# Widening the first key half straight from PSUM in the score-key path, with the wait tables and reader assignment adjusted to match

A Trainium2 kernel in raw Bass, reviewed for correctness before it was run.

## The reference

~~~python
import numpy as np
import jax
import jax.numpy as jnp
def _softmax(x, axis=-1):
    return jax.nn.softmax(x, axis=axis)
def _gelu(x):
    return jax.nn.gelu(x, approximate=True)
def _silu(x):
    return jax.nn.silu(x)
def _sigmoid(x):
    return jax.nn.sigmoid(x)
def _layernorm(x, axis=-1, eps=1e-05):
    m = jnp.mean(x, axis=axis, keepdims=True)
    v = jnp.var(x, axis=axis, keepdims=True)
    return (x - m) / jnp.sqrt(v + eps)
def _scatter_add(tgt, idx, src, axis=0):
    return tgt.at[idx].add(src)
def _segment_sum(src, seg, n):
    return jax.ops.segment_sum(src, seg, n)
kernel_name = 'mk_xattn_ffn_d1_seqx_r8_2c07eb'
def setup_inputs(seed: int=0):
    np.random.seed(seed)
    _w = jnp.asarray
    def _rec_inputs():
        import jax
        import jax.numpy as jnp
        _rk = jax.random.key(seed)
        x = 7.22e-05 + 1 * jax.random.normal(jax.random.fold_in(_rk, 1), (16, 56, 256), jnp.float32)
        _lenS = 56 - jax.random.randint(jax.random.fold_in(_rk, 7), (16,), 0, max(1, 56 // 4) + 1, jnp.int32)
        _lenS2 = 1500 - jax.random.randint(jax.random.fold_in(_rk, 8), (16,), 0, max(1, 1500 // 4) + 1, jnp.int32)
        _ctx_512P = jax.random.normal(jax.random.fold_in(_rk, 11), (16, 16, 64), jnp.float32)
        _ctx_512c = jax.random.dirichlet(jax.random.fold_in(_rk, 511), 0.3 * jnp.ones((16,), jnp.float32), (16, 1500))
        _ctx_512t = jnp.einsum('bsk,bkd->bsd', _ctx_512c, _ctx_512P)
        _ctx_512t = _ctx_512t * jax.lax.rsqrt(jnp.mean(jnp.square(_ctx_512t)) + 1e-12) * 0.953939
        ctx_512 = -0.000514642 + 1.00011 * (_ctx_512t + 0.3 * jax.random.normal(jax.random.fold_in(_rk, 611), (16, 1500, 64), jnp.float32))
        return (x, ctx_512)
    x, ctx_512 = _rec_inputs()
    def _L0_xattn_setup():
        import jax, jax.numpy as jnp
        import numpy as np
        B, S, H, NH, L = (2, 256, 256, 16, 64)
        HD = H // NH
        key = jax.random.key(seed)
        k1, k2, k3, k4, k5 = jax.random.split(key, 5)
        scale = 0.02
        return {'q': jax.random.normal(k1, (B, S, H), dtype=jnp.float32), 'latent_kv': jax.random.normal(k2, (B, S, L), dtype=jnp.float32), 'Wq': jax.random.normal(k3, (H, H), dtype=jnp.float32) * scale, 'Wkv_expand': jax.random.normal(k4, (2 * H, L), dtype=jnp.float32) * scale, 'Wout': jax.random.normal(k5, (H, H), dtype=jnp.float32) * scale}
    _L0_xattn_all = _L0_xattn_setup()
    _L0_xattn_in = {k: v for k, v in _L0_xattn_all.items() if k in ('Wq', 'Wkv_expand', 'Wout')}
    del _L0_xattn_all
    def _L0_ffn_setup():
        import jax, jax.numpy as jnp
        import numpy as np
        EPS = 1e-05
        def _quant_weight(w):
            scale = jnp.mean(jnp.abs(w)) + EPS
            wq = jnp.clip(jnp.round(w / scale), -1.0, 1.0)
            return (wq, scale)
        def _quant_act(x):
            s = jnp.max(jnp.abs(x), axis=-1, keepdims=True) / 127.0 + EPS
            xq = jnp.clip(jnp.round(x / s), -128.0, 127.0)
            return (xq, s)
        def _qlinear(x, w):
            wq, ws = _quant_weight(w)
            xq, xs = _quant_act(x)
            y = jnp.einsum('bsi,oi->bso', xq, wq)
            return y * xs * ws
        key = jax.random.key(seed)
        k1, k2, k3, k4 = jax.random.split(key, 4)
        H, I = (256, 1024)
        x = jax.random.normal(k1, (4, 512, H), dtype=jnp.float32)
        w_gate = jax.random.normal(k2, (I, H), dtype=jnp.float32) * (1.0 / np.sqrt(H))
        w_up = jax.random.normal(k3, (I, H), dtype=jnp.float32) * (1.0 / np.sqrt(H))
        w_down = jax.random.normal(k4, (H, I), dtype=jnp.float32) * (1.0 / np.sqrt(I))
        return {'x': x, 'w_gate': w_gate, 'w_up': w_up, 'w_down': w_down}
    _L0_ffn_all = _L0_ffn_setup()
    _L0_ffn_in = {k: v for k, v in _L0_ffn_all.items() if k in ('w_gate', 'w_up', 'w_down')}
    del _L0_ffn_all
    return {'x': x, 'ctx_512': ctx_512, 'L0_xattn_Wq': _L0_xattn_in['Wq'], 'L0_xattn_Wkv_expand': _L0_xattn_in['Wkv_expand'], 'L0_xattn_Wout': _L0_xattn_in['Wout'], 'L0_ffn_w_gate': _L0_ffn_in['w_gate'], 'L0_ffn_w_up': _L0_ffn_in['w_up'], 'L0_ffn_w_down': _L0_ffn_in['w_down']}
def reference(x, ctx_512, L0_xattn_Wq, L0_xattn_Wkv_expand, L0_xattn_Wout, L0_ffn_w_gate, L0_ffn_w_up, L0_ffn_w_down):
    import jax
    import jax.numpy as jnp
    def _L0_xattn_ref(q, latent_kv, Wq, Wkv_expand, Wout):
        import jax, jax.numpy as jnp
        import numpy as np
        B, S, H, NH, L = (2, 256, 256, 16, 64)
        HD = H // NH
        b, sq, _ = q.shape
        sk = latent_kv.shape[1]
        qp = q @ Wq.T
        kv = latent_kv @ Wkv_expand.T
        k, v = jnp.split(kv, 2, axis=-1)
        qh = qp.reshape(b, sq, NH, HD).transpose(0, 2, 1, 3)
        kh = k.reshape(b, sk, NH, HD).transpose(0, 2, 1, 3)
        vh = v.reshape(b, sk, NH, HD).transpose(0, 2, 1, 3)
        inv_sqrt_d = 1.0 / jnp.sqrt(jnp.float32(HD))
        scores = jnp.einsum('bhqd,bhkd->bhqk', qh, kh) * inv_sqrt_d
        causal = jnp.tril(jnp.ones((sq, sk), dtype=bool))
        scores = jnp.where(causal, scores, jnp.finfo(scores.dtype).min)
        attn = jax.nn.softmax(scores, axis=-1)
        out = jnp.einsum('bhqk,bhkd->bhqd', attn, vh)
        out = out.transpose(0, 2, 1, 3).reshape(b, sq, H)
        return out @ Wout.T
    def _L0_ffn_ref(x, w_gate, w_up, w_down):
        import jax, jax.numpy as jnp
        import numpy as np
        EPS = 1e-05
        def _quant_weight(w):
            scale = jnp.mean(jnp.abs(w)) + EPS
            wq = jnp.clip(jnp.round(w / scale), -1.0, 1.0)
            return (wq, scale)
        def _quant_act(x):
            s = jnp.max(jnp.abs(x), axis=-1, keepdims=True) / 127.0 + EPS
            xq = jnp.clip(jnp.round(x / s), -128.0, 127.0)
            return (xq, s)
        def _qlinear(x, w):
            wq, ws = _quant_weight(w)
            xq, xs = _quant_act(x)
            y = jnp.einsum('bsi,oi->bso', xq, wq)
            return y * xs * ws
        gate = jax.nn.silu(_qlinear(x, w_gate))
        up = _qlinear(x, w_up)
        return _qlinear(gate * up, w_down)
    x = x + _L0_xattn_ref(_layernorm(x, axis=-1), ctx_512, L0_xattn_Wq, L0_xattn_Wkv_expand, L0_xattn_Wout)
    x = x + _L0_ffn_ref(_layernorm(x, axis=-1), L0_ffn_w_gate, L0_ffn_w_up, L0_ffn_w_down)
    return x
_drawn_inputs = setup_inputs
def setup_inputs(seed=0):
    import zlib
    import numpy as np
    out = dict(_drawn_inputs(seed))
    spreads = {}
    factors = {'L0_xattn_Wq': 62.609}
    for name, (base, spread) in spreads.items():
        noise = np.random.default_rng([zlib.crc32(name.encode()), seed]).standard_normal(out[name].shape)
        drawn = base * np.exp(spread * noise) if base else spread * noise
        out[name] = jnp.asarray(drawn.astype(out[name].dtype))
    for name, factor in factors.items():
        out[name] = (out[name] * factor).astype(out[name].dtype)
    return out
~~~

## The kernel before

This version passed the check below.

Parts that the change does not touch are left out, as marked.

~~~python
from contextlib import ExitStack
from concourse import mybir
F32, BF16, F16 = mybir.dt.float32, mybir.dt.bfloat16, mybir.dt.float16
ALU = mybir.AluOpType
ACT = mybir.ActivationFunctionType
AX_X = mybir.AxisListType.X
P = 128
EPS = 1e-5
NEG = -3.0e38
MAGIC = 1.5 * 2.0 ** 23
CODED = MAGIC + 0x4600
NT_SLOT0 = 8
GU0 = NT_SLOT0
HT0 = GU0 + 2
DN0 = HT0 + 1
OP_SLOTS = [3, 4, 5, 6, 7, 8, 9]
AMAX_SLOTS = [4, 5, 6, 7, 8, 10, 11]
XQ_SLOTS = [5, 6, 7, 8, 10, 12, 13]
LN1_SLOTS = {-1: [1, 2], 0: [3], 1: [4], 2: [5], 3: [6]}
ABS_SLOTS = {(1, 'vector'): [0], (2, 'scalar'): [1], (3, 'scalar'): [2]}
MEAN_SLOTS = [2, 3, 4]
ROUND_SLOTS = [3, 3, 4, 4, 5, 5]
SIGN_SLOTS = [4, 4, 5, 5, 6, 6]
WARM_PRODUCTS = 9
WARM_MORE = {('wkvT', 1): 3, ('ctxT', 0): 1}
X_PARTS = [(0, 1), (1, 3), (3, 7)]
SYNC_LOADS = ['x0', 'ctx0', 'ctx1', 'x1', 'x2', 'f0', 'wo0', 'f1', 'f2']
ACT_LOADS = ['wkv0', 'ctx2', 'ctx3', 'wq0', 'tables']
K_FIRST, K_REST, K_ALL = (0, 1), (1, 4), (0, 4)
MISC_JOBS = {-1: [('wkvT', 0), ('wkvT', 1), ('ctxT', 0), ('wqT', 0), ('k', 0, K_FIRST, (0, 1)), ('xT', 0), ('q', 0, 1),
                  ('ctxT', 1)],
             0: [('k', 0, K_REST, (0,)), ('k', 1, K_ALL, (0,)), ('k', 0, K_REST, (1,)), ('k', 1, K_ALL, (1,)),
                 ('xT', 1), ('q', 1, 2), ('v', 0), ('v', 2)],
             1: [('xT', 2), ('xT', 3), ('q', 2, 4)],
             2: [('v', 1), ('v', 3)],
             3: [('woT', 0), ('xT', 4), ('xT', 5), ('q', 4, 6)],
             4: [('xT', 6)],
             5: [('q', 6, 8)]}
VECTOR_READS = [('wkvT', 1), ('ctxT', 0), ('k', 0, K_FIRST, (0, 1)), ('k', 0, K_REST, (1,)), ('k', 1, K_ALL, (1,)), ('xT', 1)]
SUB_BEHIND = {0: 2, 1: 2}
KEY_GROUPS = [[(1, 2), (2, 4)], [(0, 2), (2, 4)]]
WIDENINGS = {0: [(0, 0, 0), (0, 1, 0), (0, 0, 1), (0, 1, 1)],
             2: [(1, 0, 0), (1, 1, 0)],
             3: [(1, 0, 1), (1, 1, 1)]}
ROUNDER = [('gpsimd', 'gpsimd'), ('gpsimd', 'gpsimd'), ('gpsimd', 'gpsimd'), ('gpsimd', 'gpsimd'), ('gpsimd', 'gpsimd'),
           ('gpsimd', 'gpsimd'), ('vector', 'gpsimd')]
FINISHER = ['gpsimd', 'gpsimd', 'gpsimd', 'gpsimd', 'gpsimd', 'vector', 'vector']
def xattn_ffn(nc, x, ctx_512, wq, wkv, wout, w_gate, w_up, w_down, out):
    B, S, C = x.shape
    L = ctx_512.shape[2]
    I = w_gate.shape[0]
    HD = 16
    R = 3
    NB = 4
    NH = C // HD
    T = B * S
    NT = T // P
    HALVES = C // P
    NP = B // 2
    PJ = NP // 2
    Q = 64
    RH = Q // HD
    HV = HD + 1
    CT = 2 * 2 * S
    KT = PJ * 2 * S
    VB = 4
    NC8 = I // P
    GC = 512
    NG = I // GC
    HC = GC // P
    WN = I * C
    WF = WN // P
    PIECE = 1024
    NPIECE = WF // PIECE
    SCALE = float(HD) ** -0.5
    assert T % P == 0 and S <= Q and HALVES == 2 and NG == 2 and KT <= 512 and NT == 7 and L == Q and NP == GU0
    SLOTS = DN0 + NT
    OP_AT = {s: t for t, s in enumerate(OP_SLOTS)}
    AMAX_AT = {s: t for t, s in enumerate(AMAX_SLOTS)}
    for slots in (OP_SLOTS, AMAX_SLOTS, MEAN_SLOTS, ROUND_SLOTS, SIGN_SLOTS):
        assert slots == sorted(slots)
    assert len(OP_AT) == len(AMAX_AT) == NT
    DV = 1
    assert [t for s in sorted(LN1_SLOTS) for t in LN1_SLOTS[s]] == list(range(DV, NT)) and max(LN1_SLOTS) <= OP_SLOTS[0]
    K_JOBS = [job for s in sorted(MISC_JOBS) for job in MISC_JOBS[s] if job[0] == "k"]
    Q_JOBS = [job for s in sorted(MISC_JOBS) for job in MISC_JOBS[s] if job[0] == "q"]
    misc = {s: list(MISC_JOBS.get(s, [])) for s in range(-1, SLOTS)}
    for w in range(3):
        misc[MEAN_SLOTS[w]] += [("mean", w)]
    for t in range(NT):
        misc[XQ_SLOTS[t]] += [("xqT", t)]
    def ht_halves(t):
        return [("ht", t, 0), ("ht", t, 1)] if t == NT - 1 else [("ht", t, None)]
    misc_no = {job: n for n, job in enumerate(misc[-1])}
    for s in range(SLOTS):
# ... lines 96 to 102 left out
        for job in at_jobs + tr_jobs + misc[s] + op_jobs + pv_jobs + at_last + ht_jobs + dn_jobs:
            misc_no[job] = len(misc_no)
    def reader(job):
        return "vector" if job in VECTOR_READS else "scalar"
    with ExitStack() as ctx:
        def sb(name, shape, dt=F32):
            return ctx.enter_context(nc.sbuf_tensor(name, shape, dt))
        def sem(name):
            return ctx.enter_context(nc.semaphore(name))
# ... lines 112 to 118 left out
        xnT = sb("xnT", [P, HALVES, T])
        wqT = sb("wqT", [P, HALVES, C])
        woT = sb("woT", [P, HALVES, C])
        wkvT = sb("wkvT", [P, 2 * C])
        ctxT = sb("ctxT", [P, KT + Q - S])
        kT = sb("kT", [P, 2, HALVES, KT])
        k_wide = sb("k_wide", [P, 2, HALVES, RH, KT])
        qT = sb("qT", [P, HALVES, B, Q])
        v_wide = sb("v_wide", [P, B, NH // 2, 2 * HV])
# ... lines 128 to 136 left out
        causal = sb("causal", [P, S], BF16)
        head_mask = sb("head_mask", [P, 2 * RH])
        parity_mask = sb("parity_mask", [P, 2])
        minus_half = sb("minus_half", [P, 2])
# ... lines 141 to 163 left out
        hT = sb("hT", [P, 2, NC8, P], BF16)
        o_sb = k_wide[:, 0, 0, :, :].rearrange("p h k -> p (h k)").rearrange("p (t c) -> p t c", t=NT)
        g_sb = wf_sb[:, 0, :].rearrange("p (n i) -> p n i", n=2)
        h_int = wf_sb[:, 1, :].rearrange("p (n c i) -> p n c i", n=2, c=NG)
        SC = ctx.enter_context(nc.psum_tensor("sc", [P, 4, 512], F32))
        MI = [ctx.enter_context(nc.psum_tensor(f"bank{i}", [P, 512], F32)) for i in range(NB)]
# ... lines 170 to 183 left out
        veps_first, rstd_first, xn_first = sem("veps_first"), sem("rstd_first"), sem("xn_first")
        kw_ready = [[sem(f"kw_ready{c}{g}") for g in range(len(KEY_GROUPS[c]))] for c in range(2)]
        misc_written = sem("misc_written")
        misc_read = [sem(f"misc_read{i}") for i in range(NB)]
# ... lines 188 to 202 left out
        def rounded(t, c):
            e = ROUNDER[t][c]
            return hint_ready[e, c], sum(ROUNDER[i][c] == e for i in range(t + 1))
        def wait_read(eng, *jobs):
            for bank in range(NB):
                counts = [misc_no[j] // NB + 1 for j in jobs if misc_no[j] % NB == bank]
                if counts:
                    eng.wait_ge(misc_read[bank], max(counts))
        def misc_read_at(job):
            return misc_read[misc_no[job] % NB], misc_no[job] // NB + 1
# ... lines 213 to 216 left out
        CONSTS = ["ident", "minus_half", "head_mask", "sel", "causal", "ident_h"]
        def const(eng, name):
            eng.wait_ge(const_ready, CONSTS.index(name) + 1)
        def x_part(t):
            return next(i for i, (a, b) in enumerate(X_PARTS) if a <= t < b)
        def widen(eng, ops, c, hf, g):
            j0, j1 = KEY_GROUPS[c][g]
            cols = slice(2 * S * j0, 2 * S * j1)
            n = 2 * S * (j1 - j0)
            const(eng, "head_mask")
            wait_read(eng, *[job for job in K_JOBS if job[1] == c and job[2][0] <= j0 < job[2][1] and hf in job[3]])
            ops.tensor_tensor(k_wide[:, c, hf, :, cols], kT[:, c, hf, None, cols].to_broadcast([P, RH, n]),
                              head_mask[:, 0:RH, None].to_broadcast([P, RH, n]),
                              ALU.mult).then_inc(kw_ready[c][g], 1)
        x_v = x.rearrange("b s c -> (b s) c").rearrange("(t p) c -> p t c", p=P)
        out_v = out.rearrange("b s c -> (b s) c").rearrange("(t p) c -> p t c", p=P)
        def round_h(eng, ops, engine, t, c):
            if ROUNDER[t][c] != engine:
                return
            eng.wait_ge(r_ready, t + 1)
            if t >= 2:
                eng.wait_ge(misc_written, misc_no[("ht", t - 2, None)] + 1)
            ops.tensor_scalar(h_int[:, t % 2, c, :], h_sb[:, t % 3, GC * c:GC * c + GC], r_tok[:, 1, t:t + 1], CODED,
                              ALU.mult, ALU.add).then_inc(hint_ready[engine, c], 1)
        block = ctx.enter_context(nc.Block())
        def load(eng, name):
            kind, i = (name[:-1], int(name[-1])) if name[-1].isdigit() else (name, 0)
            if kind == "x":
                a, b = X_PARTS[i]
                eng.dma_start(x_sb[:, a:b, :], x_v[:, a:b, :]).then_inc(x_in[i], 16)
            elif kind == "ctx":
                eng.dma_start(ctx_sb[S // 2 * i:S // 2 * i + S // 2, :, :],
                              ctx_512[i::4, 0:S, :].rearrange("b (k e) l -> k b (e l)", e=2)).then_inc(ctx_in, 16)
            elif kind == "wkv":
                eng.dma_start(wkv_sb[:, :, :], wkv.rearrange("(p o) c -> p o c", o=4)).then_inc(wkv_in, 16)
            elif kind == "wq":
                eng.dma_start(wq_sb[:, :, :], wq.rearrange("(o p) c -> p o c", p=P)).then_inc(wq_in, 16)
            elif kind == "wo":
                eng.dma_start(wo_sb[:, :, :], wout.rearrange("(o p) c -> p o c", p=P)).then_inc(wo_in, 16)
            else:
                w = (w_gate, w_up, w_down)[i]
                eng.dma_start(wf_sb[:, i, :].rearrange("p (a c) -> p a c", c=w.shape[1]),
                              w.rearrange("(a p) c -> p a c", p=P)).then_inc(wf_in[i], 16)
        def read_misc(eng, copy, job):
            n = misc_no[job]
            kind, i = job[0], job[1]
            bank = MI[n % NB]
            eng.wait_ge(misc_written, n + 1)
            if kind == "wkvT":
                last = copy(wkvT[:, :].rearrange("l (p o) -> l o p", o=4)[:, 2 * i:2 * i + 2, :],
                            bank[:, 0:2 * P].rearrange("l (o p) -> l o p", o=2))
            elif kind == "ctxT":
                last = copy(ctxT[:, KT // 2 * i:KT // 2 * i + KT // 2].rearrange("l (k e) -> l e k", e=2),
                            bank[:, 0:KT // 2].rearrange("l (e k) -> l e k", e=2))
            elif kind == "k" and job[2] == K_FIRST:
                const(eng, "head_mask")
                for hf in job[3]:
                    last = nc.vector.tensor_tensor(k_wide[:, i, hf, :, 0:2 * S],
                                                   bank[:, None, 2 * S * hf:2 * S * hf + 2 * S].to_broadcast([P, RH, 2 * S]),
                                                   head_mask[:, 0:RH, None].to_broadcast([P, RH, 2 * S]), ALU.mult)
            elif kind == "k":
                (j0, j1), hfs = job[2:]
                width = 2 * S * (j1 - j0)
                last = copy(kT[:, i, hfs[0]:hfs[-1] + 1, 2 * S * j0:2 * S * j1],
                            bank[:, 0:len(hfs) * width].rearrange("p (i k) -> p i k", i=len(hfs)))
            elif kind in ("wqT", "woT"):
                last = copy((wqT if kind == "wqT" else woT)[:, :, :],
                            bank[:, :].rearrange("p (i o) -> p i o", i=HALVES))
            elif kind == "xT":
                last = copy(xnT[:, :, P * i:P * i + P], bank[:, 0:C].rearrange("p (i o) -> p i o", i=HALVES))
            elif kind == "q":
                p0, p1 = job[1:]
                last = copy(qT[:, :, 2 * p0:2 * p1, 0:S],
                            bank[:, 0:2 * CT * (p1 - p0) // 2].rearrange("p (i b q) -> p i b q", i=HALVES, q=S), scale=SCALE)
            elif kind == "v":
                eng.wait_ge(pads_ready, 1)
                for par in range(2):
                    last = copy(v_wide[:, VB * i:VB * i + VB, :, HV * par:HV * par + HD],
                                bank[:, :].rearrange("p (b h d) -> p b h d", b=VB, d=HD),
                                scale=parity_mask[:, par:par + 1])
            elif kind == "mean":
                last = copy(w_scale[:, i:i + 1], bank[:, 0:1], bias=EPS)
            elif kind == "tr":
                if i >= 2:
                    eng.wait_ge(misc_written, misc_no[("pv", i - 2)] + 1)
                n0 = 4 * 2 * S * job[2]
                last = nc.scalar.activation(pT[:, i % 2, n0:n0 + 4 * 2 * S].rearrange("p (m b q) -> p m b q", m=4, b=2),
                                            bank[:, :].rearrange("p (m b q) -> p m b q", m=4, b=2)[:, :, :, 0:S], ACT.Exp)
            elif kind == "aT":
                last = copy(attnT[:, :, 2 * S * i:2 * S * i + 2 * S].rearrange("p i (b q) -> p i b q", b=2),
                            bank[:, 0:C].rearrange("p (i b q) -> p i b q", i=HALVES, b=2)[:, :, :, 0:S])
            elif kind == "xqT":
                codes = bank[:, :].bitcast(F16)[:, 0:C].rearrange("p (i o) -> p i o", i=HALVES)
                last = copy(xqT[:, i, :, :], codes, scale=256.0, bias=-1536.0)
            elif kind == "ht":
                if i >= 2:
                    eng.wait_ge(misc_written, misc_no[("dn", i - 2)] + 1)
                c0, c1 = (0, NC8) if job[2] is None else (HC * job[2], HC * job[2] + HC)
                codes = bank[:, :].bitcast(F16)[:, 0:P * (c1 - c0)]
                last = copy(hT[:, i % 2, c0:c1, :], codes.rearrange("p (c q) -> p c q", q=P), scale=256.0, bias=-1536.0)
            last.then_inc(misc_read[n % NB], 1)
        @block.sync
        def _(sp):
            for name in SYNC_LOADS:
                load(sp, name)
# ... lines 322 to 331 left out
        def _(pool):
# ... lines 333 to 345 left out
            done(nc.gpsimd.memset(minus_half[:, :], -0.5))
            link(nc.gpsimd.memset(head_mask[:, :], 1.0))
            link(nc.gpsimd.affine_select(out=head_mask[:, :], in_=head_mask[:, :], compare_op=ALU.is_ge, fill=0.0,
                                         base=0, pattern=[[-HD, 2 * RH]], channel_multiplier=1))
            link(nc.gpsimd.affine_select(out=head_mask[:, :], in_=head_mask[:, :], compare_op=ALU.is_ge, fill=0.0,
                                         base=HD - 1, pattern=[[HD, 2 * RH]], channel_multiplier=-1))
            done(nc.gpsimd.tensor_tensor(head_mask[:, 0:RH], head_mask[:, 0:RH], head_mask[:, RH:2 * RH], ALU.add))
            link(nc.gpsimd.memset(sel[:, :], 0.0))
            link(diagonal(sel[:, :], 0, Q))
# ... lines 355 to 358 left out
            done(nc.gpsimd.affine_select(out=causal[Q:, :], in_=causal[Q:, :], compare_op=ALU.is_ge, fill=NEG,
                                         base=0, pattern=[[-1, S]], channel_multiplier=1))
            const(pool, "causal")
            link(nc.gpsimd.memset(ident_h[:, :], 0.0))
            done(diagonal(ident_h[:, :], 0, P))
            def moments_to_factors(i):
                pool.wait_ge(mv_ready, i + 1)
                nc.gpsimd.tensor_scalar(veps[:, i:i + 1], mv[:, i:i + 1, 1], 1.0, EPS,
                                        ALU.mult, ALU.add).then_inc(veps_ready, 1)
                nc.gpsimd.tensor_scalar(negm[:, i:i + 1], mv[:, i:i + 1, 0], -1.0, 1.0,
                                        ALU.mult, ALU.mult).then_inc(negm_ready, 1)
            def power(i):
                pool.wait_ge(veps_ready, i + 1 - DV)
                nc.gpsimd.tensor_tensor(rstd[:, i:i + 1], veps[:, i:i + 1], minus_half[:, 0:1],
                                        ALU.pow).then_inc(rstd_ready, 1)
            def normalise(i, t, dst, ready):
                pool.wait_ge(negm_ready, i + 1 - DV)
                pool.wait_ge(rstd_ready, i + 1 - DV)
                nc.gpsimd.tensor_scalar(dst, x_sb[:, t, :], negm[:, i:i + 1], rstd[:, i:i + 1],
                                        ALU.add, ALU.mult).then_inc(ready, 1)
            def first_layer_norm(s):
                for t in LN1_SLOTS.get(s, []):
                    moments_to_factors(t)
                    power(t)
                    if t >= 4:
                        pool.wait_ge(misc_written, misc_no[("xT", t - 4)] + 1)
                    normalise(t, t, xn_sb[:, t % 4, :], xn_ready)
            for t in range(DV):
# ... lines 387 to 390 left out
            def widen_k(s):
                for c, hf, g in WIDENINGS.get(s, []):
                    widen(pool, nc.gpsimd, c, hf, g)
            def second_variance(s):
                if s in OP_AT:
# ... lines 396 to 406 left out
            def round_tokens(s):
                if s in AMAX_AT:
# ... lines 409 to 412 left out
                    nc.gpsimd.tensor_scalar(y_int[:, t % 2, :], y_sb[:, t % 2, :], r_tok[:, 0, t:t + 1], CODED,
                                            ALU.mult, ALU.add).then_inc(yint_ready, 1)
            def round_weights(s):
                for i in range(3 * NPIECE):
# ... lines 417 to 449 left out
        def _(act):
            def load_tables(function):
                nc.scalar.activation(table_out[:, :], table_in[:, :], function)
            for name in ACT_LOADS:
# ... lines 454 to 456 left out
                else:
                    load(act, name)
            def copy(dst, src, scale=1.0, bias=0.0):
                return nc.scalar.activation(dst, src, ACT.Copy, scale=scale, bias=bias)
            for job in misc[-1]:
# ... lines 462 to 490 left out
            def silu_gate(s, c):
                t = s - GU0
                if 0 <= t < NT:
# ... lines 494 to 498 left out
                    nc.scalar.activation(g_sb[:, t % 2, GC * c:GC * c + GC], SC[:, j % 4, :], ACT.Silu,
                                         scale=s_out[:, 0, t:t + 1]).then_inc(silu_ready, 1)
            def read_gated(s):
                if 0 <= s - HT0 < NT:
                    read_misc(act, copy, ht_halves(s - HT0)[0])
            def scale_down_product(s):
                t = s - DN0
                if 0 <= t < NT and FINISHER[t] != "vector":
# ... lines 507 to 509 left out
                    nc.scalar.activation(o_sb[:, t, :], MI[n % NB][:, 0:C], ACT.Copy,
                                         scale=s_out[:, 2, t:t + 1]).then_inc(misc_read[n % NB], 1)
            for s in range(NT_SLOT0):
                read_attention(s - 2)
# ... lines 514 to 529 left out
        def _(dve):
            def copy(dst, src, scale=None, bias=None):
                if bias is not None:
                    return nc.vector.tensor_scalar(dst, src, 1.0 if scale is None else scale, bias, ALU.mult, ALU.add)
# ... lines 534 to 558 left out
            for t in range(DV):
                ln1_moments(t, t + 1)
                dve.wait_ge(mv_ready, t + 1)
                nc.vector.tensor_scalar(veps[:, t:t + 1], mv[:, t, 1:2], 1.0, EPS,
                                        ALU.mult, ALU.add).then_inc(veps_first, 1)
            for t in range(DV):
                dve.wait_ge(rstd_first, t + 1)
                nc.vector.tensor_scalar(xn_sb[:, t, :], x_sb[:, t, :], mv[:, t, 0:1], rstd[:, t:t + 1],
                                        ALU.subtract, ALU.mult).then_inc(xn_first, 1)
            for job in misc[-1]:
                if reader(job) == "vector":
# ... lines 570 to 599 left out
            def divide_by_sums(u):
                if 0 <= u < NP:
                    n = misc_no[("pv", u)]
                    sums = MI[n % NB][:, 0:NH * HV].rearrange("p (h d) -> p h d", h=NH)
                    dve.wait_ge(misc_written, n + 1)
                    nc.vector.reciprocal(rden[:, u % 2, :, None], sums[:, :, HD:HV]).then_inc(rden_ready, 1)
                    dve.wait_ge(rden_ready, u + 1)
                    if u >= 2:
                        dve.wait_ge(misc_written, misc_no[("aT", u - 2)] + 1)
                    nc.vector.tensor_tensor(attn[:, u % 2, :].rearrange("p (h d) -> p h d", h=NH), sums[:, :, 0:HD],
                                            rden[:, u % 2, :, None].to_broadcast([P, NH, HD]),
                                            ALU.mult).then_inc(misc_read[n % NB], 1)
            def first_moments(s):
                for t in LN1_SLOTS.get(s, []):
# ... lines 614 to 637 left out
            def token_scales(s):
                if s in AMAX_AT:
                    t = AMAX_AT[s]
                    dve.wait_ge(y_amax_ready, t + 1)
                    nc.vector.tensor_scalar(s_tok[:, 0, t:t + 1], amax[:, 0, t:t + 1], 1.0 / 127.0, EPS,
                                            ALU.mult, ALU.add).then_inc(y_scale_ready, 1)
            def invert_token_scales(s):
                if s in AMAX_AT:
# ... lines 646 to 648 left out
            def gate_up_scales(s):
                if s in AMAX_AT:
# ... lines 651 to 653 left out
                    nc.vector.tensor_tensor(s_out[:, 0:2, t], w_scale[:, 0:2], s_tok[:, 0, t:t + 1].to_broadcast([P, 2]),
                                            ALU.mult).then_inc(gu_scale_ready, 1)
            def invert_weight_scale(s):
                for w in range(3):
# ... lines 658 to 660 left out
            def gate_times_up(s, c):
                t = s - GU0
                if 0 <= t < NT:
# ... lines 664 to 669 left out
                    nc.vector.scalar_tensor_tensor(h_sb[:, t % 3, cols], SC[:, j % 4, :], s_out[:, 1, t:t + 1],
                                                   g_sb[:, t % 2, cols], ALU.mult, ALU.mult).then_inc(h_ready, 1)
            def gated_maxima(s):
                t = s - GU0
# ... lines 674 to 677 left out
            def gated_scales(s):
                t = s - GU0
                if 0 <= t < NT:
                    dve.wait_ge(h_amax_ready, t + 1)
                    nc.vector.tensor_scalar(s_tok[:, 1, t:t + 1], amax[:, 1, t:t + 1], 1.0 / 127.0, EPS,
                                            ALU.mult, ALU.add).then_inc(h_scale_ready, 1)
            def invert_gated_scales(s):
                t = s - GU0
                if 0 <= t < NT:
# ... lines 687 to 689 left out
                    nc.vector.tensor_tensor(s_out[:, 2, t:t + 1], s_tok[:, 1, t:t + 1], w_scale[:, 2:3],
                                            ALU.mult).then_inc(dn_scale_ready, 1)
            def round_gated(s, c):
                t = s - GU0
# ... lines 694 to 698 left out
            def add_down_product(s):
                t = s - DN0
                if 0 <= t < NT:
# ... lines 702 to 706 left out
                    nc.vector.scalar_tensor_tensor(o_sb[:, t, :], MI[n % NB][:, 0:C], s_out[:, 2, t:t + 1],
                                                   x_sb[:, t, :], ALU.mult, ALU.add).then_inc(misc_read[n % NB], 1)
            for s in range(NT_SLOT0):
                divide_by_sums(s - 2)
# ... lines 711 to 713 left out
                subtract_maxima(s)
                read_misc_banks(s, SUB_BEHIND.get(s, 0), None)
                first_moments(s)
                sum_magnitudes(s)
# ... lines 718 to 724 left out
            for s in range(NT_SLOT0, SLOTS):
# ... lines 726 to 733 left out
                second_moments(s)
                read_misc_banks(s, 0, None)
                if s == NT_SLOT0:
                    divide_by_sums(s - 1)
# ... lines 738 to 747 left out
        def _(pe):
# ... lines 749 to 755 left out
            def write_values(i):
                jobs = [("v", i), ("v", i + 2)]
                assert misc_no[jobs[1]] == misc_no[jobs[0]] + 1
                wait_read(pe, ("wkvT", 0), ("wkvT", 1), ("ctxT", 0), ("ctxT", 1))
                pe.wait_ge(pads_ready, 1)
                both = [take_bank(job) for job in jobs]
                wv = wkvT[:, C:2 * C].rearrange("l (h e d) -> l e h d", e=2, d=HD)
                for b in range(VB):
                    c0 = S * (VB * i + b)
                    for half in range(2):
                        rows = slice(Q * half, Q * half + Q)
                        for par in range(2):
                            last = mm(both[half][Q * par:Q * par + Q, P * b:P * b + P], ctxT[rows, c0:c0 + Q],
                                      wv[rows, par, :, :], start=True, stop=True)
                            if b == VB - 1 and par == 1:
                                last.then_inc(misc_written, 1)
            def write_misc(job):
# ... lines 773 to 777 left out
                bank = take_bank(job)
                if kind == "wkvT":
                    const(pe, "ident")
                    pe.wait_ge(wkv_in, 16)
                    for o in range(2):
                        for c in range(2):
                            last = mm(bank[Q * c:Q * c + Q, P * o:P * o + P], wkv_sb[:, 2 * i + o, :], ident[:, :],
                                      start=True, stop=True)
                elif kind == "ctxT":
                    pe.wait_ge(ctx_in, 64)
                    for e in range(2):
                        for c in range(2):
                            last = mm(bank[Q * c:Q * c + Q, 2 * S * e:2 * S * e + 2 * S],
                                      ctx_sb[:, 2 * c + i, L * e:L * e + L], ident[0:2 * S, 0:2 * S], start=True, stop=True)
                elif kind == "k":
                    rows = slice(Q * i, Q * i + Q)
                    (j0, j1), hfs = job[2:]
                    n = 2 * S * (j1 - j0)
                    wait_read(pe, ("wkvT", 0), ("wkvT", 1), ("ctxT", 0), *[("ctxT", 1)] * (j1 > 2))
                    for k, hf in enumerate(hfs):
                        last = mm(bank[:, n * k:n * k + n], wkvT[rows, P * hf:P * hf + P],
                                  ctxT[rows, 2 * S * j0:2 * S * j1], start=True, stop=True)
                elif kind in ("wqT", "woT"):
                    pe.wait_ge(wq_in if kind == "wqT" else wo_in, 16)
                    w = wq_sb if kind == "wqT" else wo_sb
                    for a in range(HALVES):
                        for o in range(HALVES):
                            last = nc.tensor.transpose(bank[:, C * a + P * o:C * a + P * o + P],
                                                       w[:, o, P * a:P * a + P], ident[:, :])
                elif kind == "xT":
                    if i < DV:
                        pe.wait_ge(xn_first, i + 1)
                    else:
                        pe.wait_ge(xn_ready, i + 1 - DV)
                    for a in range(HALVES):
                        last = nc.tensor.transpose(bank[:, P * a:P * a + P], xn_sb[:, i % 4, P * a:P * a + P],
                                                   ident[:, :])
                elif kind == "q":
                    p0, p1 = job[1:]
                    n = 2 * S * (p1 - p0)
                    t = (2 * S * p1 - 1) // P
                    wait_read(pe, ("wqT", 0), *[("xT", n) for n in range(t + 1)])
                    for o in range(HALVES):
                        for a in range(HALVES):
                            last = mm(bank[:, n * o:n * o + n], wqT[:, a, P * o:P * o + P],
                                      xnT[:, a, 2 * S * p0:2 * S * p1], start=(a == 0), stop=(a == HALVES - 1))
                elif kind == "mean":
                    pe.wait_ge(pads_ready, 2)
                    pe.wait_ge(asum_ready[i], 1)
                    last = mm(bank[:, 0:1], mean_w[:, :], asum[:, i:i + 1], start=True, stop=True)
                elif kind == "xqT":
                    pe.wait_ge(yint_ready, i + 1)
                    const(pe, "ident_h")
                    codes = y_int[:, i % 2, :].bitcast(F16)
                    for a in range(HALVES):
                        last = nc.tensor.transpose(bank[:, :].bitcast(F16)[:, P * a:P * a + P],
                                                   codes[:, 2 * P * a:2 * P * a + 2 * P:2], ident_h[:, :])
                last.then_inc(misc_written, 1)
            def scores(s):
                u = s
                if u >= NP:
                    return
                c, j = divmod(u, PJ)
                b = 2 * (u % 2)
                if u >= 2:
                    pe.wait_ge(sub_ready, u - 1)
                if u == 0:
                    const(pe, "causal")
                    pe.wait_ge(pads_ready, 1)
                wait_read(pe, *[job for job in Q_JOBS if job[1] == u])
                if u == 0:
                    wait_read(pe, ("k", 0, K_FIRST, (0, 1)))
                for g, (j0, _) in enumerate(KEY_GROUPS[c]):
                    if j0 == j:
                        pe.wait_ge(kw_ready[c][g], HALVES)
                for r in range(2):
                    rows = slice(Q * r, Q * r + Q)
                    for par in range(2):
                        out_ = SC[Q * par:Q * par + Q, b + r, 0:2 * CT].rearrange("p (h k) -> p h k", k=S)
                        mm(out_, sel[rows, :], causal[rows, None, :].to_broadcast([Q, 2 * RH, S]), start=True, stop=False)
                for hf in range(HALVES):
                    for r in range(2):
                        rows = slice(Q * r, Q * r + Q)
                        for par in range(2):
                            c0 = S * (2 * j + par)
                            out_ = SC[Q * par:Q * par + Q, b + r, CT * hf:CT * hf + CT]
                            last = mm(out_.rearrange("p (h k) -> p h k", k=S), qT[rows, hf, 2 * u + par, :],
                                      k_wide[rows, c, hf, :, c0:c0 + S], start=False, stop=(hf == HALVES - 1))
                last.then_inc(scores_written, 1)
            def transpose_scores(s):
                u = s - 1
                if 0 <= u < NP:
                    pe.wait_ge(sub_ready, u + 1)
                    for r in range(2):
                        bank = take_bank(("tr", u, r))
                        for m in range(4):
                            h0 = 2 * RH * r + 2 * m
                            last = nc.tensor.transpose(bank[:, P * m:P * m + P],
                                                       shifted[:, u % R, h0:h0 + 2, :].rearrange("p h k -> p (h k)"),
                                                       ident[:, :])
                        last.then_inc(misc_written, 1)
            def products_with_v(s):
                u = s - 1
                if 0 <= u < NP:
                    bank = take_bank(("pv", u))
                    wait_read(pe, ("tr", u, 0), ("tr", u, 1), ("v", u // 2))
                    for m in range(NH // 2):
                        r, hf, e = m // 4, m % 4 // 2, m % 2
                        jp = 4 * hf + 2 * r + e
                        for par in range(2):
                            c0 = 2 * S * m + S * par
                            last = mm(bank[Q * par:Q * par + Q, 2 * HV * jp:2 * HV * jp + 2 * HV], pT[:, u % 2, c0:c0 + Q],
                                      v_wide[:, 2 * u + par, jp, :], start=True, stop=True)
                    last.then_inc(misc_written, 1)
            def transpose_attention(u):
                if 0 <= u < NP:
                    bank = take_bank(("aT", u))
                    wait_read(pe, ("pv", u))
                    for a in range(HALVES):
                        last = nc.tensor.transpose(bank[:, P * a:P * a + P], attn[:, u % 2, P * a:P * a + P], ident[:, :])
                    last.then_inc(misc_written, 1)
            def gate_up(s, c):
                t = s - GU0
                if 0 <= t < NT:
                    for w in range(2):
# ... lines 903 to 907 left out
                        if j >= 4:
                            pe.wait_ge((silu_ready, h_ready)[w], (j - 4) // 2 + 1)
                        if c == 0 and w == 0:
                            wait_read(pe, ("xqT", t))
                        for a in range(HALVES):
# ... lines 913 to 926 left out
            def output_projection(s):
                if s in OP_AT:
                    t = OP_AT[s]
                    need = (P * (t + 1) - 1) // (2 * S)
                    bank = take_bank(("op", t))
                    wait_read(pe, ("woT", 0), *[("aT", u) for u in range(need + 1)])
                    for a in range(HALVES):
                        last = mm(bank[:, 0:C], attnT[:, a, P * t:P * t + P], woT[:, a, :],
                                  start=(a == 0), stop=(a == HALVES - 1))
                    last.then_inc(misc_written, 1)
# ... lines 937 to 951 left out
            def down_projection(s):
                t = s - DN0
                if 0 <= t < NT:
# ... lines 955 to 957 left out
                    for c in range(NC8):
                        if c % HC == 0 and c // HC < len(ht_halves(t)):
                            wait_read(pe, ht_halves(t)[c // HC])
                        last = mm(bank[:, 0:C], hT[:, t % 2, c, :], wdT[:, :, c, :],
# ... lines 962 to 983 left out
_INS = ["x", "ctx_512", "L0_xattn_Wq", "L0_xattn_Wkv_expand", "L0_xattn_Wout",
        "L0_ffn_w_gate", "L0_ffn_w_up", "L0_ffn_w_down"]
_OUTS = [((16, 56, 256), "float32")]
def kernel(**inputs):
# ... lines 988 to 993 left out
    for name in _INS:
        a = _np.ascontiguousarray(inputs[name])
        arrays[f"in_{name}_dram"] = a
        args.append(nc.dram_tensor(f"in_{name}_dram", a.shape, _mybir.dt.from_np(a.dtype), kind="ExternalInput").ap())
    for i, (shape, dtype) in enumerate(_OUTS):
        dt = _mybir.dt.from_np(_np.dtype(dtype))
        args.append(nc.dram_tensor(f"out_{i}_dram", shape, dt, kind="ExternalOutput").ap())
# ... lines 1001 to 1004 left out
~~~

## The change

Apart from the first pair (K_FIRST), the keys of the first half of the batch pairs used to be copied from PSUM to `kT` and then multiplied by the head mask on GpSimd into `k_wide`. The change drops that middle step: the engine that empties the PSUM bank now writes the masked copies itself. ScalarE does this with four scaled copies and VectorE with one broadcast multiply. The score products then wait for those bank reads instead of `kw_ready`, and `xT` 1 moves to ScalarE to balance the load. GpSimd keeps only the widenings of the second half.

~~~diff
--- before.py
+++ after.py
@@ -26,22 +26,14 @@
 X_PARTS = [(0, 1), (1, 3), (3, 7)]
 SYNC_LOADS = ['x0', 'ctx0', 'ctx1', 'x1', 'x2', 'f0', 'wo0', 'f1', 'f2']
 ACT_LOADS = ['wkv0', 'ctx2', 'ctx3', 'wq0', 'tables']
 K_FIRST, K_REST, K_ALL = (0, 1), (1, 4), (0, 4)
-MISC_JOBS = {-1: [('wkvT', 0), ('wkvT', 1), ('ctxT', 0), ('wqT', 0), ('k', 0, K_FIRST, (0, 1)), ('xT', 0), ('q', 0, 1),
-                  ('ctxT', 1)],
-             0: [('k', 0, K_REST, (0,)), ('k', 1, K_ALL, (0,)), ('k', 0, K_REST, (1,)), ('k', 1, K_ALL, (1,)),
-                 ('xT', 1), ('q', 1, 2), ('v', 0), ('v', 2)],
-             1: [('xT', 2), ('xT', 3), ('q', 2, 4)],
-             2: [('v', 1), ('v', 3)],
-             3: [('woT', 0), ('xT', 4), ('xT', 5), ('q', 4, 6)],
-             4: [('xT', 6)],
-             5: [('q', 6, 8)]}
-VECTOR_READS = [('wkvT', 1), ('ctxT', 0), ('k', 0, K_FIRST, (0, 1)), ('k', 0, K_REST, (1,)), ('k', 1, K_ALL, (1,)), ('xT', 1)]
+MISC_JOBS = {-1: [("wkvT", 0), ("wkvT", 1), ("ctxT", 0), ("wqT", 0), ("k", 0, K_FIRST, (0, 1)), ("xT", 0), ("q", 0, 1), ("ctxT", 1)], 0: [("k", 0, K_REST, (0,)), ("k", 1, K_ALL, (0,)), ("k", 0, K_REST, (1,)), ("k", 1, K_ALL, (1,)), ("xT", 1), ("q", 1, 2), ("v", 0), ("v", 2)], 1: [("xT", 2), ("xT", 3), ("q", 2, 4)], 2: [("v", 1), ("v", 3)], 3: [("woT", 0), ("xT", 4), ("xT", 5), ("q", 4, 6)], 4: [("xT", 6)], 5: [("q", 6, 8)]}
+VECTOR_READS = [('wkvT', 1), ('ctxT', 0), ('k', 0, K_FIRST, (0, 1)),('k', 0, K_REST, (1,)), ('k', 1, K_ALL, (1,))]
 SUB_BEHIND = {0: 2, 1: 2}
-KEY_GROUPS = [[(1, 2), (2, 4)], [(0, 2), (2, 4)]]
-WIDENINGS = {0: [(0, 0, 0), (0, 1, 0), (0, 0, 1), (0, 1, 1)],
-             2: [(1, 0, 0), (1, 1, 0)],
+WIDE = [('k', 0, K_FIRST, (0, 1)), ('k', 0, K_REST, (0,)), ('k', 0, K_REST, (1,))]
+KEY_GROUPS = [[], [(0, 2), (2, 4)]]
+WIDENINGS = {2: [(1, 0, 0), (1, 1, 0)],
              3: [(1, 0, 1), (1, 1, 1)]}
 ROUNDER = [('gpsimd', 'gpsimd'), ('gpsimd', 'gpsimd'), ('gpsimd', 'gpsimd'), ('gpsimd', 'gpsimd'), ('gpsimd', 'gpsimd'),
            ('gpsimd', 'gpsimd'), ('vector', 'gpsimd')]
 FINISHER = ['gpsimd', 'gpsimd', 'gpsimd', 'gpsimd', 'gpsimd', 'vector', 'vector']
@@ -267,14 +259,22 @@
                             bank[:, 0:2 * P].rearrange("l (o p) -> l o p", o=2))
             elif kind == "ctxT":
                 last = copy(ctxT[:, KT // 2 * i:KT // 2 * i + KT // 2].rearrange("l (k e) -> l e k", e=2),
                             bank[:, 0:KT // 2].rearrange("l (e k) -> l e k", e=2))
-            elif kind == "k" and job[2] == K_FIRST:
+            elif kind == "k" and job in WIDE and reader(job) == "scalar":
                 const(eng, "head_mask")
+                (j0, j1), (hf,) = job[2:]
+                for h in range(RH):
+                    last = nc.scalar.activation(k_wide[:, i, hf, h, 2 * S * j0:2 * S * j1], bank[:, 0:2 * S * (j1 - j0)],
+                                                ACT.Copy, scale=head_mask[:, h:h + 1])
+            elif kind == "k" and job in WIDE:
+                const(eng, "head_mask")
+                (j0, j1), hfs = job[2:]
+                n = 2 * S * (j1 - j0)
                 for hf in job[3]:
-                    last = nc.vector.tensor_tensor(k_wide[:, i, hf, :, 0:2 * S],
-                                                   bank[:, None, 2 * S * hf:2 * S * hf + 2 * S].to_broadcast([P, RH, 2 * S]),
-                                                   head_mask[:, 0:RH, None].to_broadcast([P, RH, 2 * S]), ALU.mult)
+                    last = nc.vector.tensor_tensor(k_wide[:, i, hf, :, 2 * S * j0:2 * S * j1],
+                                                   bank[:, None, n * (hf - hfs[0]):n * (hf - hfs[0]) + n].to_broadcast([P, RH, n]),
+                                                   head_mask[:, 0:RH, None].to_broadcast([P, RH, n]), ALU.mult)
             elif kind == "k":
                 (j0, j1), hfs = job[2:]
                 width = 2 * S * (j1 - j0)
                 last = copy(kT[:, i, hfs[0]:hfs[-1] + 1, 2 * S * j0:2 * S * j1],
@@ -844,13 +844,12 @@
                 if u == 0:
                     const(pe, "causal")
                     pe.wait_ge(pads_ready, 1)
                 wait_read(pe, *[job for job in Q_JOBS if job[1] == u])
-                if u == 0:
-                    wait_read(pe, ("k", 0, K_FIRST, (0, 1)))
+                wait_read(pe, *[job for job in WIDE if job[1] == c and job[2][0] <= j < job[2][1]])
                 for g, (j0, _) in enumerate(KEY_GROUPS[c]):
                     if j0 == j:
-                        pe.wait_ge(kw_ready[c][g], HALVES)
+                        pe.wait_ge(kw_ready[c][g], sum(cg == (c, g) for ws in WIDENINGS.values() for cg in [(w[0], w[2]) for w in ws]))
                 for r in range(2):
                     rows = slice(Q * r, Q * r + Q)
                     for par in range(2):
                         out_ = SC[Q * par:Q * par + Q, b + r, 0:2 * CT].rearrange("p (h k) -> p h k", k=S)
~~~

## The check

The check is the build for the chip, then a run in the instruction-level simulator with its race detector on. The run must end, and the outputs must be finite and agree with the reference within bounds. The ways it can end:

A. it passes
B. a data race: two accesses to the same memory (SBUF, PSUM or DRAM) that nothing orders, a PSUM bank conflict among them
C. a semaphore race: a wait that different increments can meet, or an increment or clear that is not ordered with a wait and can change what the wait sees
D. deadlock or hang: instructions wait on each other for ever, whether the build finds the cycle, the simulator stops, or the run times out
E. NaN or inf turns up in an output or on the way
F. wrong values: finite, but they differ from the reference by more than the check allows
G. a read of memory that was never written or still holds another tile's data, or an access out of bounds
H. the build refuses the kernel: no space, an operand or instruction that the hardware rules do not allow, or a check of the builder such as low-precision accumulation
I. the chip stops the program with an error

## The review, before the run

**Bank release semaphore (least trusted).** `read_misc` starts with `n = misc_no[job]`, picks `bank = MI[n % NB]`, and ends with `last.then_inc(misc_read[n % NB], 1)`. The new VectorE branch assigns `n = 2 * S * (j1 - j0)` in between. The final increment therefore uses a column width in place of the job number.

Job numbers: `misc[-1]` holds eight jobs, 0 to 7, with K_FIRST at 4. Slot 0 has no attention jobs yet, so its list starts at 8:
- 8 is K_REST hf 0
- 9 is K_ALL hf 0
- 10 is K_REST hf 1
- 11 is K_ALL hf 1
- 12 is `xT` 1
- 13 is `q` 1
- 14 is `v` 0

Two jobs take the VectorE branch.
- K_FIRST: `n` = 112 and 112 % 4 = 0. Job 4 is in bank 0, so this one is right by luck.
- K_REST hf 1: `n` = 336 and 336 % 4 = 0. Job 10 is in bank 2, so the increment goes to `misc_read[0]` and `misc_read[2]` never gets it.

**What follows on `misc_read[0]`.** Its third increment should be ScalarE's read of job 8. VectorE's stray increment after job 10 is not ordered with that one, because both depend only on earlier PE writes. PE's bank wait for job 12 needs `misc_read[0]` >= 3, and either increment can meet it.

The wait for `xT` 1 before `q` 1 needs >= 4 (12 // 4 + 1). Jobs 0, 4, 8 and the stray increment already give 4, before ScalarE has written `xnT` columns 128 to 255. That could become a read of unwritten or racing `xnT`.

By estimate, ScalarE's four copies of 336 columns finish before VectorE's 1344-element multiply of a later job. An actual overwrite of bank 0 during its read is therefore less likely than the ambiguous wait.

**What follows on `misc_read[2]`.** Jobs 2 and 6 bring it to 2. The bank wait for job 14 and the new wait in `scores(1)` for job 10 both need 3. PE stops there for ever unless the race detector reports first. The ambiguous increments come earlier in the run than this stall.

**Checked and found safe.**
- The ScalarE branch does not touch `n`, so job 8 releases bank 0 correctly. Releasing only on the last of four copies follows the `v` reads.
- `head_mask[:, h:h + 1]` as a scale operand has a precedent in `parity_mask`. `const(eng, "head_mask")` orders it after GpSimd's write.
- Bank slices: PE writes columns 0:336 for a one-half job. The readers take 0:336, and `n * (hf - hfs[0])` is 0 for hf 1. K_FIRST gives 0 and 112.
- `k_wide` coverage for c = 0: columns 0:112 from K_FIRST, 112:448 from K_REST, both halves and all four heads. Nothing is left unwritten.
- `kT[:, 0]` is no longer written. It is also no longer read, since the only widenings left have c = 1.
- `kw_ready[0]` is an empty list. For c = 1 the computed count is 2 per group, matching two `widen` increments.
- Dropping the GpSimd widening loses no order that the first layer norm needs: `mv_ready`, `xn_ready` and `misc_written` still carry it.
- `o_sb` overlays `k_wide[:, 0, 0]`, but is written long after the scores, through the same chain as before.
- Moving `xT` 1 to ScalarE adds no cycle. ScalarE already waited for job 13, which PE writes later.
- Numerics: multiplying by 0 or 1 in fp32 is exact, so the values would be unchanged.

**Which report comes first.** The stray increment breaks the one-order rule of `misc_read[0]` before PE gets stuck at bank 2. A detector that follows semaphores during the run should stop there. If it does not, the run hangs or reads `xnT` too early.

Chances: A 2%, B 12%, C 51%, D 27%, E 2%, F 1%, G 3%, H 1%, I 1%.

Forecast: C.

## The result

The version failed with a semaphore race.

~~~text
SemaphoreRace: PE (I-1053) waits for semaphore $132 misc_read0 >= 3, which can be met by Activation (I-351) (incremented it to 3) and also by DVE (I-621) (incremented it to 4): on hardware the wait may pass after either.
~~~

## The repair

A later version passed the same check. Against the failing version:

~~~diff
--- before.py
+++ after.py
@@ -21,20 +21,20 @@
 MEAN_SLOTS = [2, 3, 4]
 ROUND_SLOTS = [3, 3, 4, 4, 5, 5]
 SIGN_SLOTS = [4, 4, 5, 5, 6, 6]
 WARM_PRODUCTS = 9
 WARM_MORE = {('wkvT', 1): 3, ('ctxT', 0): 1}
 X_PARTS = [(0, 1), (1, 3), (3, 7)]
 SYNC_LOADS = ['x0', 'ctx0', 'ctx1', 'x1', 'x2', 'f0', 'wo0', 'f1', 'f2']
 ACT_LOADS = ['wkv0', 'ctx2', 'ctx3', 'wq0', 'tables']
 K_FIRST, K_REST, K_ALL = (0, 1), (1, 4), (0, 4)
-MISC_JOBS = {-1: [("wkvT", 0), ("wkvT", 1), ("ctxT", 0), ("wqT", 0), ("k", 0, K_FIRST, (0, 1)), ("xT", 0), ("q", 0, 1), ("ctxT", 1)], 0: [("k", 0, K_REST, (0,)), ("k", 1, K_ALL, (0,)), ("k", 0, K_REST, (1,)), ("k", 1, K_ALL, (1,)), ("xT", 1), ("q", 1, 2), ("v", 0), ("v", 2)], 1: [("xT", 2), ("xT", 3), ("q", 2, 4)], 2: [("v", 1), ("v", 3)], 3: [("woT", 0), ("xT", 4), ("xT", 5), ("q", 4, 6)], 4: [("xT", 6)], 5: [("q", 6, 8)]}
-VECTOR_READS = [('wkvT', 1), ('ctxT', 0), ('k', 0, K_FIRST, (0, 1)),('k', 0, K_REST, (1,)), ('k', 1, K_ALL, (1,))]
+MISC_JOBS = {-1: [("wkvT", 0), ("wkvT", 1), ("ctxT", 0), ("wqT", 0), ("k", 0, K_FIRST, (0, 1)), ("xT", 0), ("q", 0, 1), ("ctxT", 1)], 0: [("k", 0, K_REST, (0,)), ("k", 1, K_ALL, (0,)), ("xT", 1), ("k", 0, K_REST, (1,)), ("k", 1, K_ALL, (1,)), ("q", 1, 2), ("v", 0), ("v", 2)], 1: [("xT", 2), ("xT", 3), ("q", 2, 4)], 2: [("v", 1), ("v", 3)], 3: [("woT", 0), ("xT", 4), ("xT", 5), ("q", 4, 6)], 4: [("xT", 6)], 5: [("q", 6, 8)]}
+VECTOR_READS = [('wkvT', 1), ('ctxT', 0), ('k', 0, K_FIRST, (0, 1)),('k', 0, K_REST, (0,))]
 SUB_BEHIND = {0: 2, 1: 2}
 WIDE = [('k', 0, K_FIRST, (0, 1)), ('k', 0, K_REST, (0,)), ('k', 0, K_REST, (1,))]
 KEY_GROUPS = [[], [(0, 2), (2, 4)]]
 WIDENINGS = {2: [(1, 0, 0), (1, 1, 0)],
              3: [(1, 0, 1), (1, 1, 1)]}
 ROUNDER = [('gpsimd', 'gpsimd'), ('gpsimd', 'gpsimd'), ('gpsimd', 'gpsimd'), ('gpsimd', 'gpsimd'), ('gpsimd', 'gpsimd'),
            ('gpsimd', 'gpsimd'), ('vector', 'gpsimd')]
 FINISHER = ['gpsimd', 'gpsimd', 'gpsimd', 'gpsimd', 'gpsimd', 'vector', 'vector']
 def xattn_ffn(nc, x, ctx_512, wq, wkv, wout, w_gate, w_up, w_down, out):
~~~

## Why

**The fault.** `read_misc` sets `n = misc_no[job]`, picks `bank = MI[n % NB]`, and ends with `last.then_inc(misc_read[n % NB], 1)`. The rewritten VectorE branch puts `n = 2 * S * (j1 - j0)` between the two, so the final increment picks its semaphore from a column width. With S = 56 the width is 112 for K_FIRST and 336 for K_REST. Both are multiples of 4, so every job that takes this branch credits `misc_read[0]`, whichever bank it read. The ScalarE branch does not assign `n`.

**The arithmetic of the message.** Jobs in `misc[-1]` are numbered 0 to 7. If slot 0 starts with its misc jobs (part of that numbering is left out), K_REST half 0 is job 8, K_REST half 1 is job 10 and `xT` 1 is job 12. The increments of `misc_read[0]` are then:
- job 0, read by ScalarE: 1
- job 4 (K_FIRST), read by VectorE: 2. 112 % 4 and 4 % 4 are both 0, so this one is right by coincidence.
- job 8, read by ScalarE: 3
- job 10, read by VectorE: 4. This one belongs to `misc_read[2]`.

This matches the tool: Activation "incremented it to 3" and DVE "incremented it to 4". The two reads run on different engines, and in `read_misc` each waits only for PE's writes through `misc_written` and for `head_mask` through `const_ready`. Nothing shown orders one after the other, so PE's wait for 3 can be met by either.

More than one PE wait asks for 3 here: by the numbering the bank wait for job 12 in `take_bank`, whose body is left out, and the `wait_read` of job 8 in `scores(1)`, repeated in `scores(2)` and `scores(3)`. The bank wait belongs to slot 0, so it should come first and is the likely I-1053, but PE's slot loop is left out and the message does not settle it.

The same misdirected increment leaves `misc_read[2]` at 2 after jobs 2 and 6. `scores(1)` needs 10 // 4 + 1 = 3 for job 10, and job 14 reuses the bank. The run stopped at the race, so the stall that follows was not run.

**What the repair does.** The VectorE branch still contains `n = 2 * S * (j1 - j0)`. The line that removes the failure is `VECTOR_READS`: it takes out `('k', 0, K_REST, (1,))` and puts in `('k', 0, K_REST, (0,))`.
- K_REST half 0 is now read by VectorE as job 8. 336 % 4 equals 8 % 4, so the increment goes to the right semaphore.
- K_REST half 1 goes through the ScalarE branch, which keeps the job number.

Every increment in this schedule then goes to the bank that was read. The failing program is cured, and the check is not merely silenced. The faulty line remains, though, and would fail again for any VectorE job in `WIDE` whose number is not a multiple of 4.

The new order in `MISC_JOBS` moves `xT` 1 to 10, K_REST half 1 to 11 and K_ALL half 1 to 12. Job 8 keeps its number, so the order is not needed for the cure. Moving K_ALL half 1 to ScalarE is not needed either: its plain copy uses `width` and never touches `n`. By this count the exchange in `VECTOR_READS` alone would send every increment to the right semaphore (not run).

The smallest repair at the source is another name for the width in the VectorE branch, with `n` left as the job number (not run).

**Not settled.** How far the simulated run would have gone past the race, and whether `xnT` or bank 0 would have been touched too early in it.

## On a chip

By the code's own counts it would do harm: `misc_read[2]` stays one short, so PE would wait for ever, the unsatisfiable wait that the Trainium skill's page "Debugging Trainium Hangs" lists as a cause of hangs. Before that, the early pass on `misc_read[0]` could let PE write bank 0 while ScalarE reads it, which the skill's page "PSUM — Partial Sum Buffer" says raises a collision error and returns wrong data. No chip run is shown.

## The review in hindsight

The review named the cause and the right letter. The deciding step was to follow `n` from `n = misc_no[job]` to the last line of `read_misc`, and then to reduce both values modulo 4: "336 % 4 = 0. Job 10 is in bank 2". From that it gave the wait for 3 and the two increments that can meet it, as the tool later printed them. Placing the ambiguous wait earlier in PE's order than the missing `misc_read[2]` count is what separated C from D.

One weak point did not affect the result. "By estimate, ScalarE's four copies of 336 columns finish before VectorE's 1344-element multiply" came without times. The order in the message, Activation to 3 and DVE to 4, agrees with it for the simulated run only. Nothing holds a chip to that order.

## What to carry to other kernels

When a branch is added inside a function that fetches an index at the top and uses it again at the bottom, check that the branch does not assign that name for another purpose. With semaphores chosen by a modulus, compute the chosen semaphore for every job that reaches the branch: here K_FIRST was right by coincidence and K_REST half 1 was not. A schedule change that makes the check pass can leave the faulty line in place, so confirm that the line itself has changed.
